# A change to a kernel

A Trainium2 kernel in raw Bass. Each change is traced through the code before it is run; then its result is given, and at the end why.

## The inputs

From the reference program:

~~~python
kernel_name = 'mk_xattn_ffn_d1_seqx_r4_4c352e'
~~~

The reference program's inputs, by name, type and shape:

~~~text
x: float32 [4, 512, 512]
ctx_1024: float32 [4, 512, 256]
L0_xattn_Wq: float32 [128, 256]
L0_xattn_bq: float32 [128]
L0_xattn_Wk: float32 [128, 256]
L0_xattn_bk: float32 [128]
L0_ffn_W_up: float32 [512, 512]
L0_ffn_W_down: float32 [512, 512]
L0_ffn_W_gate: float32 [8, 512]
L0_ffn_W_expert: float32 [512, 512]
~~~

## The kernel

This version passes the check below. Lines that stand in the diff are not repeated here, as marked.

~~~python
from contextlib import ExitStack
import concourse.bass as bass
from concourse import mybir
ALU = mybir.AluOpType
ACT = mybir.ActivationFunctionType
AX = mybir.AxisListType
F32 = mybir.dt.float32
# ... lines 8 to 14 stand in the diff
    KT = D // P
    L = LT * P
# ... lines 17 to 22 stand in the diff
        return es.enter_context(nc.sbuf_tensor(name, shape, dt))
    def bank(name):
        return es.enter_context(nc.psum_tensor(name, [P, 512], F32))
    def sem(name):
        return es.enter_context(nc.semaphore(name))
    with es:
        x_sb = sb("x_sb", [P, LT, D])
        xT_sb = sb("xT_sb", [P, KT, L])
        xT_hi = sb("xT_hi", [P, KT, L], PART)
        xT_lo = sb("xT_lo", [P, KT, L], PART)
        ctx_sb = sb("ctx_sb", [P, CT, L])
        ctx_hi = sb("ctx_hi", [P, CT, L], PART)
        ctx_lo = sb("ctx_lo", [P, CT, L], PART)
        qk_hi = sb("qk_hi", [P, 2, L], PART)
        qk_lo = sb("qk_lo", [P, 2, L], PART)
        attn = sb("attn", [P, KT, D])
        attnT_hi = sb("attnT_hi", [P, KT, D], PART)
        attnT_lo = sb("attnT_lo", [P, KT, D], PART)
        x2 = sb("x2", [P, LT, D])
        y = sb("y", [P, LT, D])
        yT_hi = sb("yT_hi", [P, KT, L], PART)
        yT_lo = sb("yT_lo", [P, KT, L], PART)
        hT_hi = sb("hT_hi", [P, KT, L], PART)
        hT_lo = sb("hT_lo", [P, KT, L], PART)
        base = sb("base", [P, LT, D])
        out_sb = sb("out_sb", [P, LT, D])
        wqk = sb("wqk", [P, CT, 2, H])
        wqk_hi = sb("wqk_hi", [P, CT, 2, H], PART)
        wqk_lo = sb("wqk_lo", [P, CT, 2, H], PART)
        bias = sb("bias", [P, 2])
        bias_scaled = sb("bias_scaled", [P, 2])
        wgate = sb("wgate", [P, KT, E])
        wgate_hl = sb("wgate_hl", [P, KT, 2, E], PART)
        wexp = sb("wexp", [P, KT, D])
        wexp_hi = sb("wexp_hi", [P, KT, D], PART)
        wexp_lo = sb("wexp_lo", [P, KT, D], PART)
        wup = sb("wup", [P, KT, D])
        wup_hi = sb("wup_hi", [P, KT, D], PART)
        wup_lo = sb("wup_lo", [P, KT, D], PART)
        wdown = sb("wdown", [P, KT, D])
        wdown_hi = sb("wdown_hi", [P, KT, D], PART)
        wdown_lo = sb("wdown_lo", [P, KT, D], PART)
        identity = sb("identity", [P, P])
        minus_half = sb("minus_half", [P, LT])
# ... lines 67 to 74 stand in the diff
        rstd1 = sb("rstd1", [P, LT])
        stats2 = sb("stats2", [P, LT, 6])
        mean_var2 = sb("mean_var2", [P, LT, 2])
        mean2 = sb("mean2", [P, LT])
        var2 = sb("var2", [P, LT])
        rstd2 = sb("rstd2", [P, LT])
        logits = sb("logits", [P, LT, E])
        top = sb("top", [P, LT, 8])
        top_one = sb("top_one", [P, LT])
        neg_top = sb("neg_top", [P, LT])
        top_exp = sb("top_exp", [P, LT, 2])
        top_sum = sb("top_sum", [P, LT])
        top_inv = sb("top_inv", [P, LT])
        top_prob = sb("top_prob", [P, LT, 2])
        route = sb("route", [P, LT])
        small = [bank("small0"), bank("small1")]
        turned = [bank("turned0"), bank("turned1")]
        big = [bank(f"big{i}") for i in range(4)]
        ctx_in, x_in, xT_in = sem("ctx_in"), sem("x_in"), sem("xT_in")
        wqk_in, wexp_in, wup_in, wdown_in = sem("wqk_in"), sem("wexp_in"), sem("wup_in"), sem("wdown_in")
        out_stored = [sem(f"out_stored{t}") for t in range(LT)]
        identity_ready = sem("identity_ready")
        wqk_hi_ready, wqk_split = sem("wqk_hi_ready"), sem("wqk_split")
        wexp_hi_ready, wexp_split = sem("wexp_hi_ready"), sem("wexp_split")
        wup_hi_ready, wup_split = sem("wup_hi_ready"), sem("wup_split")
        wdown_hi_ready, wdown_split = sem("wdown_hi_ready"), sem("wdown_split")
        ctx_hi_ready, ctx_split = sem("ctx_hi_ready"), sem("ctx_split")
        xT_hi_ready, xT_split = sem("xT_hi_ready"), sem("xT_split")
        proj_ready = sem("proj_ready")
        qk_hi_ready, qk_split = sem("qk_hi_ready"), sem("qk_split")
# ... lines 105 to 111 stand in the diff
            sem("stats1_ready"), sem("mean1_ready"), sem("var1_ready"), sem("rstd1_ready"))
        mix_ready = sem("mix_ready")
        x2_ready, stats2_ready, mean2_ready = sem("x2_ready"), sem("stats2_ready"), sem("mean2_ready")
        var2_ready, rstd2_ready, y_ready = sem("var2_ready"), sem("rstd2_ready"), sem("y_ready")
        gate_ready, logits_ready, top_ready, neg_top_ready = (
            sem("gate_ready"), sem("logits_ready"), sem("top_ready"), sem("neg_top_ready"))
        top_exp_ready, top_inv_ready, top_prob_ready, route_ready = (
            sem("top_exp_ready"), sem("top_inv_ready"), sem("top_prob_ready"), sem("route_ready"))
# ... lines 120 to 125 stand in the diff
            with eng.Fori(1, B - 1) as b:
                body(b, False, False)
            body(B - 1, False, True)
# ... lines 129 to 136 stand in the diff
            sp.dma_start(wgate[:], WgateT).then_inc(wexp_in, 16)
            sp.dma_start(wup[:], WupT).then_inc(wup_in, 16)
# ... lines 139 to 145 stand in the diff
                    sp.wait_ge(x2_ready, b * LT + LT)
                    sp.dma_start(x_sb[:], x[b + 1]).then_inc(x_in, 16)
                for t in range(LT):
                    sp.wait_ge(out_ready, b * LT + t + 1)
                    sp.dma_start(out[b, :, t, :], out_sb[:, t, :]).then_inc(out_stored[t], 16)
            over_batches(sp, body)
            for t in range(LT):
                sp.wait_ge(out_stored[t], B * 16)
        @block.tensor
        def _(pe):
            def product(bank_out, lhs_hi, lhs_lo, rhs_hi, rhs_lo, n):
                for k in range(n):
                    pe.matmul(bank_out, lhs_hi(k), rhs_hi(k), start=(k == 0), stop=False)
                    pe.matmul(bank_out, lhs_hi(k), rhs_lo(k), start=False, stop=False)
# ... lines 160 to 166 stand in the diff
            def energies(b, tiles):
# ... lines 168 to 177 stand in the diff
                    mm = pe.transpose(turned[n % 2][:, k * P:(k + 1) * P], src[:, k * P:(k + 1) * P], identity[:])
                mm.then_inc(turned_ready, 1)
            def turn_attn(b, tiles, first=False):
                for m in tiles:
                    if m >= 2 or not first:
                        pe.wait_ge(turned_split, b * (KT + LT) + m - 1)
                    pe.wait_ge(attn_ready, b * KT + m + 1)
                    turn(m, attn[:, m, :])
            def turn_y(b, t):
                pe.wait_ge(turned_split, b * (KT + LT) + KT + t - 1)
                pe.wait_ge(y_ready, b * LT + t + 1)
                turn(KT + t, y[:, t, :])
            def mix(b, t, first):
                if t == 0:
                    pe.wait_ge(turned_split, b * (KT + LT) + KT)
                    pe.wait_ge(xT_split, b + 1)
                if not first:
                    pe.wait_ge(out_ready, b * LT + t + 1 - LT)
# ... lines 196 to 222 stand in the diff
            def down(b, t, first):
                if first and t == 0:
                    pe.wait_ge(wdown_split, 1)
                if t == 0:
                    pe.wait_ge(hT_split, b * KT + KT)
                rows = slice(t * P, t * P + P)
                product(big[t][:], lambda k: hT_hi[:, k, rows], lambda k: hT_lo[:, k, rows],
                        lambda k: wdown_hi[:, k, :], lambda k: wdown_lo[:, k, :], KT).then_inc(down_ready, 1)
            pe.wait_ge(wqk_split, 1)
            project(0)
            energies(0, range(KT))
            pe.wait_ge(identity_ready, 2)
            turn_attn(0, range(KT), first=True)
            def body(b, first, last):
                mix(b, 0, first)
                mix(b, 1, first)
                mix(b, 2, first)
# ... lines 240 to 262 stand in the diff
                    turn_attn(b + 1, (0, 1))
                down(b, 2, first)
                if not last:
                    turn_attn(b + 1, (2, 3))
                down(b, 3, first)
            over_batches(pe, body)
        @block.scalar
        def _(act):
            def qk_high(b):
                for i in range(2):
                    act.wait_ge(proj_ready, b * 2 + i + 1)
                    nc.scalar.activation(qk_hi[:, i, :], small[1 - i][:], ACT.Identity,
                                         bias=bias_scaled[:, i:i + 1]).then_inc(qk_hi_ready, 1)
# ... lines 276 to 282 stand in the diff
                nc.scalar.copy(to[:, :, t * P:(t + 1) * P],
                               turned[n % 2][:].rearrange("p (k c) -> p k c", k=KT)).then_inc(turned_hi_ready, 1)
            def gate_exp(b, t):
                act.wait_ge(neg_top_ready, b * LT + t + 1)
                nc.scalar.activation(top_exp[:, t, :], top[:, t, 0:2], ACT.Exp, bias=neg_top[:, t:t + 1],
                                     scale=1 / W_SCALE, accum_out=top_sum[:, t:t + 1]).then_inc(top_exp_ready, 1)
# ... lines 289 to 319 stand in the diff
                relu_high(b, 1)
                relu_high(b, 2)
# ... lines 322 to 327 stand in the diff
                        turned_high(b + 1, m, attnT_hi, m)
# ... lines 329 to 338 stand in the diff
                    dve.wait_ge(proj_ready, b * 2)
                nc.vector.tensor_copy(ctx_hi[:], ctx_sb[:]).then_inc(ctx_hi_ready, 1)
            def xT_high(b):
                dve.wait_ge(xT_in, b * 16 + 16)
                nc.vector.tensor_copy(xT_hi[:], xT_sb[:]).then_inc(xT_hi_ready, 1)
            def qk_low(b):
                for i in range(2):
                    dve.wait_ge(qk_hi_ready, b * 2 + i + 1)
                    nc.vector.scalar_tensor_tensor(out=qk_lo[:, i, :], in0=small[1 - i][:], scalar=bias_scaled[:, i:i + 1],
                                                   in1=qk_hi[:, i, :], op0=ALU.add, op1=ALU.subtract).then_inc(qk_split, 1)
# ... lines 349 to 371 stand in the diff
                nc.vector.tensor_tensor(lo[:, :, cols], turned[n % 2][:].rearrange("p (k c) -> p k c", k=KT),
                                        hi[:, :, cols], ALU.subtract).then_inc(turned_split, 1)
            def variance1(b):
                dve.wait_ge(x_in, b * 16 + 16)
                nc.vector.bn_stats(stats1[:, 0, :], x_sb[:, 0, :]).then_inc(stats1_ready, 1)
                for t in range(1, LT):
                    dve.wait_ge(stats1_ready, b * LT + t)
                    nc.vector.bn_stats(stats1[:, t, :], x_sb[:, t, :]).then_inc(stats1_ready, 1)
                    nc.vector.bn_aggr(mean_var1[:, t - 1, :], stats1[:, t - 1, :]).then_inc(mean1_ready, 1)
                dve.wait_ge(stats1_ready, b * LT + LT)
                dve.wait_ge(mean1_ready, b * LT + LT - 1)
                nc.vector.tensor_scalar(var1[:, 0:LT - 1], mean_var1[:, 0:LT - 1, 1], EPS, A_SCALE**2,
                                        ALU.add, ALU.mult).then_inc(var1_ready, 1)
                nc.vector.bn_aggr(mean_var1[:, LT - 1, :], stats1[:, LT - 1, :]).then_inc(mean1_ready, 1)
                dve.wait_ge(mean1_ready, b * LT + LT)
                nc.vector.tensor_scalar(var1[:, LT - 1:LT], mean_var1[:, LT - 1, 1:2], EPS, A_SCALE**2,
                                        ALU.add, ALU.mult).then_inc(var1_ready, 1)
            def residual(b, t):
                dve.wait_ge(mix_ready, b * LT + t + 1)
                if t == 0:
                    dve.wait_ge(rstd1_ready, b + 1)
                nc.vector.scalar_tensor_tensor(out=x2[:, t, :], in0=big[t][:], scalar=rstd1[:, t:t + 1], in1=x_sb[:, t, :],
                                               op0=ALU.mult, op1=ALU.add).then_inc(x2_ready, 1)
                dve.wait_ge(x2_ready, b * LT + t + 1)
                nc.vector.bn_stats(stats2[:, t, :], x2[:, t, :]).then_inc(stats2_ready, 1)
                dve.wait_ge(stats2_ready, b * LT + t + 1)
                nc.vector.tensor_scalar(mean2[:, t:t + 1], stats2[:, t, 1:2], stats2[:, t, 4:5], 0.5,
                                        ALU.add, ALU.mult).then_inc(mean2_ready, 1)
                nc.vector.bn_aggr(mean_var2[:, t, :], stats2[:, t, :]).then_inc(mean2_ready, 1)
                dve.wait_ge(mean2_ready, (b * LT + t + 1) * 2)
                nc.vector.tensor_scalar(var2[:, t:t + 1], mean_var2[:, t, 1:2], EPS, None, ALU.add).then_inc(var2_ready, 1)
            def norm_y(b, t):
                dve.wait_ge(rstd2_ready, b * LT + t + 1)
                nc.vector.tensor_scalar(y[:, t, :], x2[:, t, :], mean2[:, t:t + 1], rstd2[:, t:t + 1],
# ... lines 406 to 412 stand in the diff
                nc.vector.max(top[:, t, :], logits[:, t, :]).then_inc(top_ready, 1)
# ... lines 414 to 420 stand in the diff
                nc.vector.tensor_scalar(top_prob[:, t, :], top_exp[:, t, :], top_inv[:, t:t + 1], 1 / W_SCALE,
                                        ALU.mult, ALU.mult).then_inc(top_prob_ready, 1)
                dve.wait_ge(top_prob_ready, b * LT + t + 1)
# ... lines 424 to 430 stand in the diff
                nc.vector.scalar_tensor_tensor(out=hT_lo[:, f, :], in0=big[f][:], scalar=0.0, in1=hT_hi[:, f, :],
                                               op0=ALU.max, op1=ALU.subtract).then_inc(hT_split, 1)
            def finish(b, t):
                dve.wait_ge(down_ready, b * LT + t + 1)
                if not isinstance(b, int) or b > 0:
                    dve.wait_ge(out_stored[t], b * 16)
# ... lines 437 to 455 stand in the diff
                residual(b, 2)
                norm_y(b, 1)
                turned_low(b, KT + 0, yT_hi, yT_lo, 0)
                residual(b, 3)
                norm_y(b, 2)
                turned_low(b, KT + 1, yT_hi, yT_lo, 1)
# ... lines 462 to 483 stand in the diff
                relu_low(b, 1)
                if not last:
                    xT_high(b + 1)
# ... lines 487 to 497 stand in the diff
                    turned_low(b + 1, 0, attnT_hi, attnT_lo, 0)
                    turned_low(b + 1, 1, attnT_hi, attnT_lo, 1)
                finish(b, 2)
                if not last:
                    turned_low(b + 1, 2, attnT_hi, attnT_lo, 2)
                    turned_low(b + 1, 3, attnT_hi, attnT_lo, 3)
                finish(b, 3)
            over_batches(dve, body)
        @block.gpsimd
        def _(pool):
            nc.gpsimd.memset(identity[:], 0.0).then_inc(identity_ready, 1)
            pool.wait_ge(identity_ready, 1)
            nc.gpsimd.affine_select(out=identity[:], in_=identity[:], compare_op=ALU.not_equal, fill=1.0, base=0,
# ... lines 511 to 519 stand in the diff
            def power1(b):
                pool.wait_ge(var1_ready, b * 2 + 2)
                nc.gpsimd.tensor_tensor(rstd1[:], var1[:], minus_half[:], ALU.pow).then_inc(rstd1_ready, 1)
# ... lines 523 to 536 stand in the diff
def kernel(**inputs):
    import numpy as np
    import concourse.bacc as bacc
    from concourse.bass_utils import run_bass_kernel_spmd
    def tiled(a, rows, cols):
        return np.ascontiguousarray(a.reshape(rows, P, cols).transpose(1, 0, 2))
    x = np.asarray(inputs["x"])
    ctx = np.asarray(inputs["ctx_1024"])
    B, L, D = x.shape
    C = ctx.shape[2]
    wq, wk = np.asarray(inputs["L0_xattn_Wq"]), np.asarray(inputs["L0_xattn_Wk"])
    wg = np.asarray(inputs["L0_ffn_W_gate"])
    arrays = {
        "x": np.stack([tiled(x[b], L // P, D) for b in range(B)]),
        "xT": np.stack([tiled(x[b].T, D // P, L) for b in range(B)]),
        "ctxT": np.stack([tiled(ctx[b].T, C // P, L) for b in range(B)]),
        "WqkT": np.ascontiguousarray(np.stack([tiled(wq.T, C // P, wq.shape[0]), tiled(wk.T, C // P, wk.shape[0])], axis=2)),
        "bqk": np.ascontiguousarray(np.stack([np.asarray(inputs["L0_xattn_bq"]), np.asarray(inputs["L0_xattn_bk"])], axis=1)),
        "WupT": tiled(np.asarray(inputs["L0_ffn_W_up"]).T, D // P, D),
        "WdownT": tiled(np.asarray(inputs["L0_ffn_W_down"]).T, D // P, D),
        "Wexpert": tiled(np.asarray(inputs["L0_ffn_W_expert"]), D // P, D),
        "WgateT": tiled(wg.T, D // P, wg.shape[0]),
    }
    nc = bacc.Bacc("TRN2", target_bir_lowering=False, num_devices=1)
    args = [nc.dram_tensor(f"in_{name}", a.shape, mybir.dt.from_np(a.dtype), kind="ExternalInput").ap()
            for name, a in arrays.items()]
    args.append(nc.dram_tensor("out", (B, P, L // P, D), F32, kind="ExternalOutput").ap())
    build(nc, *args)
    r = run_bass_kernel_spmd(nc, [{f"in_{name}": a for name, a in arrays.items()}], core_ids=[0])
    got = np.asarray(r.results[0]["out"]).reshape(B, P, L // P, D)
    return np.ascontiguousarray(got.transpose(0, 2, 1, 3)).reshape(B, L, D)
~~~

## The check

Each version is built for the chip and then run in the instruction-level simulator with its race detector on. The run must end, and the outputs must be finite and agree with the reference within bounds. A version can fail by a data race, a semaphore race, a deadlock, NaN or inf, wrong values, a read of memory that it has not written, or a refusal by the build. The simulator fills memory that was never written with NaN and refuses most reads of bytes that still belong to an earlier tile.

## Change 1, to the kernel above

~~~diff
--- before.py
+++ after.py
@@ -8,7 +8,6 @@
 PART = mybir.dt.float16
 P = 128
 W_SCALE = 2.0**4
-A_SCALE = 2.0**10
 EPS = 1e-5
 def build(nc, x, xT, ctxT, WqkT, bqk, WupT, WdownT, Wexpert, WgateT, out):
     B, _, LT, D = x.shape
@@ -17,6 +16,7 @@
     CT = ctxT.shape[2]
     H = WqkT.shape[3]
     E = WgateT.shape[2]
+    A_SCALE = float(D)
     assert D == L and H == P and E == 8
     es = ExitStack()
     def sb(name, shape, dt=F32):
@@ -67,8 +67,8 @@
         neg_max = sb("neg_max", [P, KT])
         row_max = sb("row_max", [P, KT])
         row_sum = sb("row_sum", [P, KT])
-        row_scale = sb("row_scale", [P, KT])
         row_mean = sb("row_mean", [P, KT])
+        row_inv = sb("row_inv", [P, KT])
         stats1 = sb("stats1", [P, LT, 6])
         mean_var1 = sb("mean_var1", [P, LT, 2])
         var1 = sb("var1", [P, LT])
@@ -105,7 +105,7 @@
         energy_ready = sem("energy_ready")
         max_ready, neg_max_ready = sem("max_ready"), sem("neg_max_ready")
         exp_ready = sem("exp_ready")
-        row_scale_ready, row_mean_ready = sem("row_scale_ready"), sem("row_mean_ready")
+        row_mean_ready, row_inv_ready = sem("row_mean_ready"), sem("row_inv_ready")
         attn_ready = sem("attn_ready")
         turned_ready, turned_hi_ready, turned_split = sem("turned_ready"), sem("turned_hi_ready"), sem("turned_split")
         stats1_ready, mean1_ready, var1_ready, rstd1_ready = (
@@ -120,6 +120,10 @@
         expert_ready, base_ready = sem("expert_ready"), sem("base_ready")
         up_ready, hT_hi_ready, hT_split = sem("up_ready"), sem("hT_hi_ready"), sem("hT_split")
         down_ready, out_ready = sem("down_ready"), sem("out_ready")
+        def energy_bank(b, m):
+            return big[m] if isinstance(b, int) and b == 0 else small[m % 2]
+        def expert_bank(t, last):
+            return small[0] if last and t == LT - 1 else big[t]
         block = es.enter_context(nc.Block())
         def over_batches(eng, body):
             body(0, True, False)
@@ -129,8 +133,6 @@
         @block.sync
         def _(sp):
             sp.dma_start(ctx_sb[:], ctxT[0]).then_inc(ctx_in, 16)
-            sp.dma_start(wqk[:], WqkT).then_inc(wqk_in, 16)
-            sp.dma_start(bias[:], bqk).then_inc(wqk_in, 16)
             sp.dma_start(xT_sb[:], xT[0]).then_inc(xT_in, 16)
             sp.dma_start(x_sb[:], x[0]).then_inc(x_in, 16)
             sp.dma_start(wexp[:], Wexpert).then_inc(wexp_in, 16)
@@ -139,7 +141,7 @@
             sp.dma_start(wdown[:], WdownT).then_inc(wdown_in, 16)
             def body(b, first, last):
                 if not last:
-                    sp.wait_ge(ctx_split, b + 1)
+                    sp.wait_ge(ctx_split, b * CT + CT)
                     sp.dma_start(ctx_sb[:], ctxT[b + 1]).then_inc(ctx_in, 16)
                     sp.wait_ge(xT_split, b + 1)
                     sp.dma_start(xT_sb[:], xT[b + 1]).then_inc(xT_in, 16)
@@ -160,7 +162,7 @@
                     mm = pe.matmul(bank_out, lhs_lo(k), rhs_hi(k), start=False, stop=(k == n - 1))
                 return mm
             def project(b):
-                pe.wait_ge(ctx_split, b + 1)
+                pe.wait_ge(ctx_split, b * CT + CT)
                 for i in range(2):
                     product(small[1 - i][:], lambda c: wqk_hi[:, c, i, :], lambda c: wqk_lo[:, c, i, :],
                             lambda c: ctx_hi[:, c, :], lambda c: ctx_lo[:, c, :], CT).then_inc(proj_ready, 1)
@@ -168,10 +170,10 @@
                 for m in tiles:
                     if m == 0:
                         pe.wait_ge(qk_split, b * 2 + 2)
-                    if m >= 2:
+                    if m >= 2 and energy_bank(b, m) is small[m % 2]:
                         pe.wait_ge(exp_ready, b * KT + m - 1)
                     rows = slice(m * P, m * P + P)
-                    product(small[m % 2][:], lambda k: qk_hi[:, 0, rows], lambda k: qk_lo[:, 0, rows],
+                    product(energy_bank(b, m)[:], lambda k: qk_hi[:, 0, rows], lambda k: qk_lo[:, 0, rows],
                             lambda k: qk_hi[:, 1, :], lambda k: qk_lo[:, 1, :], 1).then_inc(energy_ready, 1)
             def turn(n, src):
                 for k in range(KT):
@@ -196,27 +198,33 @@
                 rows = slice(t * P, t * P + P)
                 product(big[t][:], lambda k: xT_hi[:, k, rows], lambda k: xT_lo[:, k, rows],
                         lambda k: attnT_hi[:, k, :], lambda k: attnT_lo[:, k, :], KT).then_inc(mix_ready, 1)
-            def expert(b, t, first):
+            def expert(b, t, first, last):
                 if first and t == 0:
                     pe.wait_ge(wexp_split, 2)
                 pe.wait_ge(turned_split, b * (KT + LT) + KT + t + 1)
-                if t >= 1:
-                    pe.wait_ge(logits_ready, b * LT + t)
+                if t >= 2:
+                    pe.wait_ge(logits_ready, b * LT + t - 1)
                 rows = slice(t * P, t * P + P)
-                g = small[0][:, 0:2 * E]
+                g = small[t % 2][:, 0:2 * E]
                 for k in range(KT):
                     pe.matmul(g, yT_hi[:, k, rows], wgate_hl[:, k, :, :].rearrange("p a e -> p (a e)"),
                               start=(k == 0), stop=False)
                     mm = pe.matmul(g[:, 0:E], yT_lo[:, k, rows], wgate_hl[:, k, 0, :],
                                    start=False, stop=(k == KT - 1))
                 mm.then_inc(gate_ready, 1)
-                pe.wait_ge(x2_ready, b * LT + t + 1)
-                product(big[t][:], lambda k: yT_hi[:, k, rows], lambda k: yT_lo[:, k, rows],
+                if expert_bank(t, last) is big[t]:
+                    pe.wait_ge(x2_ready, b * LT + t + 1)
+                else:
+                    pe.wait_ge(logits_ready, b * LT + t)
+                product(expert_bank(t, last)[:], lambda k: yT_hi[:, k, rows], lambda k: yT_lo[:, k, rows],
                         lambda k: wexp_hi[:, k, :], lambda k: wexp_lo[:, k, :], KT).then_inc(expert_ready, 1)
-            def up(b, f, first):
+            def up(b, f, first, last):
                 if first and f == 0:
                     pe.wait_ge(wup_split, 1)
-                pe.wait_ge(base_ready, b * LT + f + 1)
+                if expert_bank(f, last) is big[f]:
+                    pe.wait_ge(base_ready, b * LT + f + 1)
+                else:
+                    pe.wait_ge(x2_ready, b * LT + f + 1)
                 rows = slice(f * P, f * P + P)
                 product(big[f][:], lambda k: wup_hi[:, k, rows], lambda k: wup_lo[:, k, rows],
                         lambda k: yT_hi[:, k, :], lambda k: yT_lo[:, k, :], KT).then_inc(up_ready, 1)
@@ -240,23 +248,27 @@
                 turn_y(b, 0)
                 mix(b, 3, first)
                 turn_y(b, 1)
-                expert(b, 0, first)
+                expert(b, 0, first, last)
                 turn_y(b, 2)
-                expert(b, 1, first)
+                expert(b, 1, first, last)
                 turn_y(b, 3)
-                expert(b, 2, first)
-                expert(b, 3, first)
-                if not last:
+                expert(b, 2, first, last)
+                if not last:
+                    expert(b, 3, first, last)
                     pe.wait_ge(logits_ready, b * LT + LT)
                     project(b + 1)
-                up(b, 0, first)
-                up(b, 1, first)
-                up(b, 2, first)
+                else:
+                    pe.wait_ge(turned_split, b * (KT + LT) + KT + LT)
+                up(b, 0, first, last)
+                up(b, 1, first, last)
+                up(b, 2, first, last)
                 if not last:
                     energies(b + 1, (0, 1))
-                up(b, 3, first)
+                up(b, 3, first, last)
                 if not last:
                     energies(b + 1, (2, 3))
+                else:
+                    expert(b, 3, first, last)
                 down(b, 0, first)
                 down(b, 1, first)
                 if not last:
@@ -276,7 +288,7 @@
             def exps(b, tiles):
                 for m in tiles:
                     act.wait_ge(neg_max_ready, b * KT + m + 1)
-                    nc.scalar.activation(attn[:, m, :], small[m % 2][:], ACT.Exp, bias=neg_max[:, m:m + 1],
+                    nc.scalar.activation(attn[:, m, :], energy_bank(b, m)[:], ACT.Exp, bias=neg_max[:, m:m + 1],
                                          scale=1 / W_SCALE**2, accum_out=row_sum[:, m:m + 1]).then_inc(exp_ready, 1)
             def turned_high(b, n, to, t):
                 act.wait_ge(turned_ready, b * (KT + LT) + n + 1)
@@ -289,31 +301,37 @@
             def relu_high(b, f):
                 act.wait_ge(up_ready, b * KT + f + 1)
                 nc.scalar.activation(hT_hi[:, f, :], big[f][:], ACT.Relu).then_inc(hT_hi_ready, 1)
-            def weight_high(arrived, n, hi, w, ready):
+            def weight_high(arrived, n, hi, w, ready, done):
                 act.wait_ge(arrived, n)
-                nc.scalar.mul(hi, w, W_SCALE).then_inc(ready, 1)
-            weight_high(wqk_in, 32, wqk_hi[:], wqk[:], wqk_hi_ready)
+                nc.scalar.mul(w, w, W_SCALE).then_inc(ready, 1)
+                act.wait_ge(ready, done + 1)
+                nc.scalar.copy(hi, w).then_inc(ready, 1)
+            act.dma_start(wqk[:], WqkT).then_inc(wqk_in, 16)
+            act.dma_start(bias[:], bqk).then_inc(wqk_in, 16)
+            act.wait_ge(wqk_in, 32)
+            nc.scalar.mul(wqk_hi[:], wqk[:], W_SCALE).then_inc(wqk_hi_ready, 1)
             nc.scalar.mul(bias_scaled[:], bias[:], W_SCALE).then_inc(wqk_hi_ready, 1)
             act.wait_ge(wqk_hi_ready, 2)
             qk_high(0)
             exps(0, range(KT))
-            weight_high(wexp_in, 32, wexp_hi[:], wexp[:], wexp_hi_ready)
-            nc.scalar.mul(wgate_hl[:, :, 0, :], wgate[:], W_SCALE).then_inc(wexp_hi_ready, 1)
+            weight_high(wexp_in, 32, wgate_hl[:, :, 0, :], wgate[:], wexp_hi_ready, 0)
+            weight_high(wexp_in, 32, wexp_hi[:], wexp[:], wexp_hi_ready, 2)
             for m in range(KT):
                 turned_high(0, m, attnT_hi, m)
             def body(b, first, last):
                 if first:
-                    weight_high(wup_in, 16, wup_hi[:], wup[:], wup_hi_ready)
+                    weight_high(wup_in, 16, wup_hi[:], wup[:], wup_hi_ready, 0)
                 turned_high(b, KT + 0, yT_hi, 0)
                 turned_high(b, KT + 1, yT_hi, 1)
+                turned_high(b, KT + 2, yT_hi, 2)
                 gate_exp(b, 0)
-                turned_high(b, KT + 2, yT_hi, 2)
+                turned_high(b, KT + 3, yT_hi, 3)
+                if first:
+                    weight_high(wdown_in, 16, wdown_hi[:], wdown[:], wdown_hi_ready, 0)
                 gate_exp(b, 1)
-                turned_high(b, KT + 3, yT_hi, 3)
                 gate_exp(b, 2)
-                gate_exp(b, 3)
-                if first:
-                    weight_high(wdown_in, 16, wdown_hi[:], wdown[:], wdown_hi_ready)
+                if not last:
+                    gate_exp(b, 3)
                 if not last:
                     qk_high(b + 1)
                 relu_high(b, 0)
@@ -322,6 +340,8 @@
                 if not last:
                     exps(b + 1, (0, 1))
                 relu_high(b, 3)
+                if last:
+                    gate_exp(b, 3)
                 if not last:
                     exps(b + 1, (2, 3))
                     for m in range(KT):
@@ -329,10 +349,6 @@
             over_batches(act, body)
         @block.vector
         def _(dve):
-            def weight_low(hi_ready, n, lo, w, hi, ready):
-                dve.wait_ge(hi_ready, n)
-                nc.vector.scalar_tensor_tensor(out=lo, in0=w, scalar=W_SCALE, in1=hi,
-                                               op0=ALU.mult, op1=ALU.subtract).then_inc(ready, 1)
             def ctx_high(b):
                 dve.wait_ge(ctx_in, b * 16 + 16)
                 if not isinstance(b, int) or b > 0:
@@ -349,23 +365,20 @@
             def maxima(b, tiles):
                 for m in tiles:
                     dve.wait_ge(energy_ready, b * KT + m + 1)
-                    nc.vector.tensor_reduce(row_max[:, m:m + 1], small[m % 2][:], AX.X, ALU.max).then_inc(max_ready, 1)
+                    nc.vector.tensor_reduce(row_max[:, m:m + 1], energy_bank(b, m)[:], AX.X, ALU.max).then_inc(max_ready, 1)
                     dve.wait_ge(max_ready, b * KT + m + 1)
                     nc.vector.tensor_scalar(neg_max[:, m:m + 1], row_max[:, m:m + 1], -1 / W_SCALE**2, None,
                                             ALU.mult).then_inc(neg_max_ready, 1)
             def normalize(b, tiles):
                 for m in tiles:
                     dve.wait_ge(exp_ready, b * KT + m + 1)
-                    nc.vector.reciprocal(row_scale[:, m:m + 1], row_sum[:, m:m + 1]).then_inc(row_scale_ready, 1)
-                    dve.wait_ge(row_scale_ready, b * KT * 2 + 2 * m + 1)
-                    nc.vector.tensor_scalar(row_scale[:, m:m + 1], row_scale[:, m:m + 1], A_SCALE, None,
-                                            ALU.mult).then_inc(row_scale_ready, 1)
-                    dve.wait_ge(row_scale_ready, b * KT * 2 + 2 * m + 2)
-                    nc.vector.tensor_scalar(row_mean[:, m:m + 1], row_sum[:, m:m + 1], row_scale[:, m:m + 1], 1.0 / D,
-                                            ALU.mult, ALU.mult).then_inc(row_mean_ready, 1)
+                    nc.vector.tensor_scalar(row_mean[:, m:m + 1], row_sum[:, m:m + 1], 1.0 / D, None,
+                                            ALU.mult).then_inc(row_mean_ready, 1)
                     dve.wait_ge(row_mean_ready, b * KT + m + 1)
-                    nc.vector.tensor_scalar(attn[:, m, :], attn[:, m, :], row_scale[:, m:m + 1], row_mean[:, m:m + 1],
-                                            ALU.mult, ALU.subtract).then_inc(attn_ready, 1)
+                    nc.vector.reciprocal(row_inv[:, m:m + 1], row_mean[:, m:m + 1]).then_inc(row_inv_ready, 1)
+                    dve.wait_ge(row_inv_ready, b * KT + m + 1)
+                    nc.vector.tensor_scalar(attn[:, m, :], attn[:, m, :], row_mean[:, m:m + 1], row_inv[:, m:m + 1],
+                                            ALU.subtract, ALU.mult).then_inc(attn_ready, 1)
             def turned_low(b, n, hi, lo, t):
                 dve.wait_ge(turned_hi_ready, b * (KT + LT) + n + 1)
                 cols = slice(t * P, (t + 1) * P)
@@ -406,7 +419,7 @@
                                         ALU.subtract, ALU.mult).then_inc(y_ready, 1)
             def gate(b, t):
                 dve.wait_ge(gate_ready, b * LT + t + 1)
-                nc.vector.tensor_reduce(logits[:, t, :], small[0][:, 0:2 * E].rearrange("p (a e) -> p e a", a=2),
+                nc.vector.tensor_reduce(logits[:, t, :], small[t % 2][:, 0:2 * E].rearrange("p (a e) -> p e a", a=2),
                                         AX.X, ALU.add).then_inc(logits_ready, 1)
                 dve.wait_ge(logits_ready, b * LT + t + 1)
                 nc.vector.tensor_reduce(top_one[:, t:t + 1], logits[:, t, :], AX.X, ALU.max).then_inc(top_ready, 1)
@@ -414,7 +427,7 @@
                 dve.wait_ge(top_ready, (b * LT + t + 1) * 2)
                 nc.vector.tensor_scalar(neg_top[:, t:t + 1], top_one[:, t:t + 1], -1 / W_SCALE, None,
                                         ALU.mult).then_inc(neg_top_ready, 1)
-            def routed(b, t):
+            def routed(b, t, last):
                 dve.wait_ge(top_exp_ready, b * LT + t + 1)
                 nc.vector.reciprocal(top_inv[:, t:t + 1], top_sum[:, t:t + 1]).then_inc(top_inv_ready, 1)
                 dve.wait_ge(top_inv_ready, b * LT + t + 1)
@@ -424,7 +437,7 @@
                 nc.vector.tensor_reduce(route[:, t:t + 1], top_prob[:, t, :], AX.X, ALU.add).then_inc(route_ready, 1)
                 dve.wait_ge(route_ready, b * LT + t + 1)
                 dve.wait_ge(expert_ready, b * LT + t + 1)
-                nc.vector.scalar_tensor_tensor(out=base[:, t, :], in0=big[t][:], scalar=route[:, t:t + 1], in1=x2[:, t, :],
+                nc.vector.scalar_tensor_tensor(out=base[:, t, :], in0=expert_bank(t, last)[:], scalar=route[:, t:t + 1], in1=x2[:, t, :],
                                                op0=ALU.mult, op1=ALU.add).then_inc(base_ready, 1)
             def relu_low(b, f):
                 dve.wait_ge(hT_hi_ready, b * KT + f + 1)
@@ -437,19 +450,21 @@
                 nc.vector.scalar_tensor_tensor(out=out_sb[:, t, :], in0=big[t][:], scalar=1 / W_SCALE**2, in1=base[:, t, :],
                                                op0=ALU.mult, op1=ALU.add).then_inc(out_ready, 1)
             ctx_high(0)
-            weight_low(wqk_hi_ready, 2, wqk_lo[:], wqk[:], wqk_hi[:], wqk_split)
+            dve.wait_ge(ctx_hi_ready, 1)
+            nc.vector.tensor_tensor(ctx_lo[:, 0, :], ctx_sb[:, 0, :], ctx_hi[:, 0, :], ALU.subtract).then_inc(ctx_split, 1)
+            dve.wait_ge(wqk_hi_ready, 2)
+            nc.vector.scalar_tensor_tensor(out=wqk_lo[:], in0=wqk[:], scalar=W_SCALE, in1=wqk_hi[:],
+                                           op0=ALU.mult, op1=ALU.subtract).then_inc(wqk_split, 1)
             xT_high(0)
             qk_low(0)
-            variance1(0)
-            maxima(0, (0, 1))
-            normalize(0, (0, 1))
-            maxima(0, (2, 3))
-            normalize(0, (2, 3))
+            maxima(0, range(KT))
+            normalize(0, range(KT))
             for m in range(KT):
                 turned_low(0, m, attnT_hi, attnT_lo, m)
-            weight_low(wexp_hi_ready, 2, wexp_lo[:], wexp[:], wexp_hi[:], wexp_split)
-            weight_low(wexp_hi_ready, 2, wgate_hl[:, :, 1, :], wgate[:], wgate_hl[:, :, 0, :], wexp_split)
+            variance1(0)
             def body(b, first, last):
+                if not last:
+                    ctx_high(b + 1)
                 residual(b, 0)
                 residual(b, 1)
                 norm_y(b, 0)
@@ -462,22 +477,16 @@
                 norm_y(b, 3)
                 gate(b, 0)
                 turned_low(b, KT + 2, yT_hi, yT_lo, 2)
-                if first:
-                    weight_low(wup_hi_ready, 1, wup_lo[:], wup[:], wup_hi[:], wup_split)
-                if not last:
-                    ctx_high(b + 1)
-                routed(b, 0)
                 gate(b, 1)
+                routed(b, 0, last)
                 turned_low(b, KT + 3, yT_hi, yT_lo, 3)
-                routed(b, 1)
                 gate(b, 2)
-                routed(b, 2)
-                gate(b, 3)
-                routed(b, 3)
-                if not last:
+                routed(b, 1, last)
+                routed(b, 2, last)
+                if not last:
+                    gate(b, 3)
+                    routed(b, 3, last)
                     qk_low(b + 1)
-                if first:
-                    weight_low(wdown_hi_ready, 1, wdown_lo[:], wdown[:], wdown_hi[:], wdown_split)
                 relu_low(b, 0)
                 if not last:
                     variance1(b + 1)
@@ -487,11 +496,15 @@
                 relu_low(b, 2)
                 if not last:
                     maxima(b + 1, (0, 1))
-                    normalize(b + 1, (0, 1))
                 relu_low(b, 3)
                 if not last:
-                    maxima(b + 1, (2, 3))
-                    normalize(b + 1, (2, 3))
+                    maxima(b + 1, (2,))
+                    normalize(b + 1, (0,))
+                    maxima(b + 1, (3,))
+                    normalize(b + 1, (1, 2, 3))
+                else:
+                    gate(b, 3)
+                    routed(b, 3, last)
                 finish(b, 0)
                 finish(b, 1)
                 if not last:
@@ -511,9 +524,14 @@
                                     pattern=[[-1, P]], channel_multiplier=1).then_inc(identity_ready, 1)
             nc.gpsimd.memset(minus_half[:], -0.5).then_inc(identity_ready, 1)
             pool.wait_ge(identity_ready, 3)
-            def ctx_low(b):
+            def ctx_low(b, tiles):
                 pool.wait_ge(ctx_hi_ready, b + 1)
-                nc.gpsimd.tensor_tensor(ctx_lo[:], ctx_sb[:], ctx_hi[:], ALU.subtract).then_inc(ctx_split, 1)
+                for c in tiles:
+                    nc.gpsimd.tensor_tensor(ctx_lo[:, c, :], ctx_sb[:, c, :], ctx_hi[:, c, :],
+                                            ALU.subtract).then_inc(ctx_split, 1)
+            def weight_low(hi_ready, n, lo, w, hi, ready):
+                pool.wait_ge(hi_ready, n)
+                nc.gpsimd.tensor_tensor(lo, w, hi, ALU.subtract).then_inc(ready, 1)
             def xT_low(b):
                 pool.wait_ge(xT_hi_ready, b + 1)
                 nc.gpsimd.tensor_tensor(xT_lo[:], xT_sb[:], xT_hi[:], ALU.subtract).then_inc(xT_split, 1)
@@ -523,14 +541,21 @@
             def power2(b, t):
                 pool.wait_ge(var2_ready, b * LT + t + 1)
                 nc.gpsimd.tensor_tensor(rstd2[:, t:t + 1], var2[:, t:t + 1], minus_half[:, 0:1], ALU.pow).then_inc(rstd2_ready, 1)
-            ctx_low(0)
+            ctx_low(0, range(1, CT))
             xT_low(0)
             power1(0)
+            weight_low(wexp_hi_ready, 4, wgate_hl[:, :, 1, :], wgate[:], wgate_hl[:, :, 0, :], wexp_split)
+            weight_low(wexp_hi_ready, 4, wexp_lo[:], wexp[:], wexp_hi[:], wexp_split)
             def body(b, first, last):
                 for t in range(LT):
                     power2(b, t)
-                if not last:
-                    ctx_low(b + 1)
+                if first:
+                    weight_low(wup_hi_ready, 2, wup_lo[:], wup[:], wup_hi[:], wup_split)
+                if not last:
+                    ctx_low(b + 1, range(CT))
+                if first:
+                    weight_low(wdown_hi_ready, 2, wdown_lo[:], wdown[:], wdown_hi[:], wdown_split)
+                if not last:
                     power1(b + 1)
                     xT_low(b + 1)
             over_batches(pool, body)
~~~

### Trace

1. Hunks in order.
   - A_SCALE changes from 2^10 to float(D), and row_scale becomes row_mean plus row_inv, with row_inv_ready.
   - energy_bank puts batch 0 energies in big[m]. expert_bank puts the last batch's t=3 product in small[0].
   - The wqk and bias DMAs move to the ACT queue. ctx_split now counts CT per batch.
   - The gate product alternates small[t % 2]. In the last batch, expert(3), gate_exp(3), gate(3) and routed(3) move after the up/relu phase.
   - weight_high scales the weight in place and then copies. weight_low moves to Pool.
   - ctx_high moves to the body start, and variance1(0) moves after the turned_low calls.
   - maxima and normalize are re-interleaved, and ctx_low is split by tile.

2. Does the new scaling agree with itself? The new row_mean is sum/D, and attn becomes (e - sum/D) * D/sum = D*e/sum - 1. The old form was A*e/sum - A/D, the same at A=D. `var1` is multiplied by A_SCALE**2, so rstd1 divides the factor out again. `row_mean_ready` is awaited before the reciprocal and `row_inv_ready` at b*KT+m+1 before attn. The values hold.

3. Does ctx_split add up? In batch 0 DVE adds 1 for tile 0 and Pool adds CT-1 for range(1, CT). Later batches take CT from Pool. The waits ask for b*CT+CT, the whole total, so the mixture of writers cannot satisfy one early. DVE waits `ctx_hi_ready, 1` before its own ctx_lo. ctx_high(b+1) needs ctx_in (b+2)*16 and proj_ready (b+1)*2. SP issues that DMA once ctx_split reaches b*CT+CT, and PE has already run project(b), so no cycle arises.

4. Weight counts. wgate takes wexp_hi_ready 1 and 2 with its internal wait at done+1=1. wexp takes 3 and 4 with its wait at 3. Pool waits 4 for both. wup and wdown go 1, 2 and Pool waits 2. wexp_split reaches 2, as PE asks. The Pool operands are all SBUF, which is legal. wqk_in reaches 32 from two DMAs and only the full 32 is awaited.

5. Batch 0 energies in big[0..3]: can mix(0, t) overwrite them early? mix(0,0) waits turned_split 4. That needs turn(3), hence attn_ready 4, exp_ready 4 and the maxima before it. All readers are finished. For b+1 with b symbolic or b=0, energy_bank returns small, and the exp_ready wait applies: m=2 waits (b+1)*KT+1 and m=3 waits (b+1)*KT+2. This closes.

6. Gate banks. t=0 uses small[0] and t=1 small[1]. t=2 waits logits_ready b*LT+1, after gate(b,0) has read small[0]. t=3 waits b*LT+2 for small[1]. The preceding batch's energy readers of small are covered through turned_split. project(b+1) waits logits_ready b*LT+LT. In the last batch the t=3 expert product goes to small[0] after logits_ready b*LT+3, so gate(b,2) is done. No two engines meet in a bank here.

7. Is there a deadlock in body 0? PE runs expert 0, turn_y 2, expert 1, turn_y 3, expert 2. ACT runs high(2), gate_exp(0), high(3). DVE runs gate 0, low 2, gate 1, routed 0, low 3, gate 2. gate(1) needs expert(1), which needs low(1); routed(0) needs gate_exp(0), which needs gate(0); low(3) needs turn_y(3), which only needs low(1), y 4 and the PE work before it. expert(2) needs low(2). All proceed. Pool gets wup_hi_ready from ACT at the body start, ctx_hi_ready from DVE at its start, and wdown_hi_ready after high(3). variance1(0) now precedes body 0 on DVE, and Pool's power1(0) waits only for it.

8. Last batch order. PE runs up 0..3, expert(3), down 0..3. up(3) asks `x2_ready, b*LT+f+1`, enough for big[3], whose only earlier reader was residual(3). up(0) reads all of yT after the added turned_split wait for KT+LT. down waits hT_split, which DVE produces in relu_low(3) before gate(3). No cycle. When down(3) writes big[3], its relu readers are finished.

9. The replaced wait in up(3) was on base_ready. Which other ordering rested on it? base[:, t, :] is written by routed on DVE with `.then_inc(base_ready, 1)` and read by finish on DVE as `in1=base[:, t, :]`. finish waits only down_ready and out_stored[t]. For t=0..2 the route is base_ready -> PE up(t) -> down -> down_ready -> finish. For t=3 in the non-last batches, up(3) still waits base_ready b*LT+4.

10. Last batch, t=3, with b=B-1. DVE issues gate(3), routed(3) writing base[:,3,:], finish(0), finish(1), finish(2), finish(3). finish(3) needs down_ready b*LT+4. down(3) follows expert(3), whose waits are turned_split and logits_ready b*LT+2 and b*LT+3, and down(0), which waits hT_split b*KT+KT. None comes from routed(3) or later. expert_ready runs from PE to DVE, before the write. The route_ready wait also precedes the write. out_stored[t] at b*16 concerns older stores. base_ready's value b*LT+4 is awaited by nobody.

11. Does the DVE queue order close it? The Trainium skill (VectorE page) says the DRAIN does not make a same-engine read-after-write safe. It also says that one intervening DVE op removed the stale read on silicon, and three finish instructions lie between. So the values would probably be right, yet no semaphore path orders the write before the read. Other same-engine reads carry waits, such as route_ready, top_prob_ready, row_mean_ready and minus_half's identity_ready 3. A detector going by completion edges reports this pair.

12. Remaining places. The tail order maxima(2), normalize(0), maxima(3) needs only exp_ready 1 and energies 3 and 4, which PE gives after exps 0 and 1. power1(b+1) overwrites rstd1 after variance1(b+1), gated by x_in and thus by x2_ready LT. row_inv replaces row_scale at equal size.

13. Weighing. Counts, banks, arithmetic and progress close. The one open edge is the write of base[:,3,:] in the last batch's routed(3) against finish(3)'s read, left without a path once up(3) waits x2_ready. The doubt is whether the detector accepts DVE program order across three intervening instructions. The forecast is a data race on base.

Verdict before the run: it fails with a data race (chance of passing: 32 in 100).

### Result

The version failed with a data race.

~~~text
RaceCondition: Single-core race (core 0)
READ(base) without proper synchronization with prior op WRITE(base) which is DVE instruction #422, but this READ is only synchronized with DVE instructions through #421.
Prior Instruction I-2073 : DVE TensorScalarPtr wait:S[expert_ready]>=16 out=[dt.float32@base_set+1536:[[2048, 128], [1, 512]]] in=[dt.float32@small0_set:[[512, 128], [1, 512]], dt.float32@route_set+3:[[4, 128], [1, 1]], dt.float32@x2_set+1536:[[2048, 128], [1, 512]]] op0=AluOpType.mult reverse0=False op1=AluOpType.add reverse1=False apply_transpose=False is_tensor_scalar_addr=False is_scalar_tensor_tensor=True is_tensor_tensor_scan=False negate_second_output=False  update:S[base_ready]++1
Current Instruction I-2085 : DVE TensorScalarPtr wait:S[out_stored3]>=48 out=[dt.float32@out_sb_set+1536:[[2048, 128], [1, 512]]] in=[dt.float32@big3_set:[[512, 128], [1, 512]], 0.00390625, dt.float32@base_set+1536:[[2048, 128], [1, 512]]] op0=AluOpType.mult reverse0=False op1=AluOpType.add reverse1=False apply_transpose=False is_tensor_scalar_addr=False is_scalar_tensor_tensor=True is_tensor_tensor_scan=False negate_second_output=False  update:S[out_ready]++1
~~~

## Trying a fix

Step 10 found it: I-2073 (#422) is `routed(3, 3, last)` writing `base+1536` after `expert_ready>=16`; I-2085 is `finish(3, 3)` reading it after `out_stored3>=48`, covered only through #421. Let `finish` wait for `base_ready` itself, 16 here, whichever wait `up` takes.

~~~diff
--- before.py
+++ after.py
@@ -445,4 +445,5 @@
                                                op0=ALU.max, op1=ALU.subtract).then_inc(hT_split, 1)
             def finish(b, t):
+                dve.wait_ge(base_ready, b * LT + t + 1)
                 dve.wait_ge(down_ready, b * LT + t + 1)
                 if not isinstance(b, int) or b > 0:
~~~

The wait counts the very write that `finish` reads, so its path no longer runs through `up`. It cannot deadlock: `routed` adds one per tile, in tile order, and stands before `finish` in the same queue. Later tiles' increments come from DVE after the counted ones, as for the waits in `up`. The reported read is the last `finish`, so little can hide behind it except wrong values; the changed scaling is the remaining doubt. Chance of passing: 92 in 100.

The patched version passed the check.

The run confirms that the added wait closes the reported pair and that no further fault follows in the simulator; the patched version was not run on a chip. The patch cures the fault with a real completion edge. For t=0..2, and for t=3 before the last batch, the wait repeats an order that `up` already gives. For t=3 in the last batch it is new, and it waits only for a write that stands earlier in the same queue. No part of the change is given up. The printed code shows no other place to mend.

## Why change 1 failed

The rule comes from the message and from the Trainium skill's VectorE page: issue order on DVE does not make a read-after-write safe. Before the change, the `base_ready` wait in `up` protected the read indirectly, through PE. That page also measured that one intervening DVE op removes the stale read, so a chip would likely read right values here (not run), though the page gives that as a measurement and not as a rule.

The trace in hindsight. The forecast was right. Step 10 decided it: it traced the waits behind `down(3)` and found none that follows `routed(3)`. Step 9 had found the removed path. The result settles step 13's doubt whether the detector accepts three intervening DVE instructions: it does not. Step 1 is wrong in one detail: `row_mean` stood before the change, and only `row_inv` is new, in place of `row_scale`, as step 12 says. The chip side of step 11 is not run. The patched version differs from the failing one only by the added wait, and its pass supports the closings in steps 2 to 8 and 12 as far as the simulator goes.

To carry over. When a change weakens or moves a wait on another engine, list every later reader and writer that relied on it indirectly, same-engine ones included, and check that each still has a semaphore path or an explicit drain between it and the earlier access in every batch, the special-cased ones included.
